# A change to a kernel

A Trainium2 kernel in raw Bass. Each change is traced through the code before it is run; then its result is given, and at the end why.

## The inputs

From the reference program:

~~~python
kernel_name = 'mk_gnn_preln_d1_gnn_r8_a7d820'
~~~

The reference program's inputs, by name, type and shape:

~~~text
x: float32 [18750, 64]
src: int32 [318750]
dst: int32 [318750]
edge_weight1: float32 [318750, 1]
L0_gnn_nbW0: float32 [64, 64]
L0_gnn_nbb0: float32 [64]
L0_gnn_selfW0: float32 [64, 64]
L0_gnn_selfb0: float32 [64]
L0_gnn_attW0: float32 [128, 1]
L0_gnn_attb0: float32 [1]
L0_gnn_nbW1: float32 [64, 64]
L0_gnn_nbb1: float32 [64]
L0_gnn_selfW1: float32 [64, 64]
L0_gnn_selfb1: float32 [64]
L0_gnn_attW1: float32 [128, 1]
L0_gnn_attb1: float32 [1]
~~~

## The kernel

This version passes the check below. Parts that the changes do not touch are left out, as marked.

~~~python
import concourse.bass as bass
from concourse import mybir
from contextlib import ExitStack
N, D, E = 18750, 64, 318750
P = 128
HI = -(-N // P)
NP = P * HI
CH = 8
SE = CH * P
RJ = 3
RP = -(-E // (SE * RJ))
NS = RP * RJ
NC = NS * CH
RW = RJ * SE
EP = NS * SE
PAD_ROW = NP
TABLE_ROWS = NP + P
GAMMA, ZETA = -0.45, 1.05
EPS_NOISE, EPS_DEG, EPS_LN = 1e-7, 1e-6, 1e-5
PIECES = 7
PH = HI // PIECES
PW = PH * D
ZW = TABLE_ROWS * D // P // 8
GH = 3
NG = HI // GH
assert HI % PIECES == 0 and HI % GH == 0 and NG % 2 == 1 and NS % 2 == 0
def build(nc, x, src, dst, noise, params, out):
    f32, bf16, i32, u16 = mybir.dt.float32, mybir.dt.bfloat16, mybir.dt.int32, mybir.dt.uint16
# ... lines 29 to 34 stand in the diff
    tab_d = [[nc.dram_tensor(f"tab_d{L}_{k}", (TABLE_ROWS, D), f32).ap() for k in range(CH)] for L in range(2)]
    ctx = ExitStack()
    with ctx:
        def sb(name, shape, dt):
            return ctx.enter_context(nc.sbuf_tensor(name, shape, dt))
        def sem(name):
            return ctx.enter_context(nc.semaphore(name))
        cur = sb("cur", [P, HI * D], f32)
        work = sb("work", [P, HI * D], f32)
        rowf = sb("rowf", [P, NC], f32)
        lof = sb("lof", [P, NC], f32)
        hif = sb("hif", [P, NC], f32)
        chif = sb("chif", [P, NC], f32)
        coli = sb("coli", [P, NC], i32)
        logit = sb("logit", [P, NC], f32)
        ga = sb("ga", [P, NC], f32)
        gb = sb("gb", [P, NC], f32)
        ones_lo = sb("ones_lo", [P, 2, SE], bf16)
        lo_bc = sb("lo_bc", [P, 2, SE], u16)
        row_bc = sb("row_bc", [P, 2, SE], u16)
        Z = sb("Z", [P, CH * (P + HI)], f32)
        G = sb("G", [P, 2, CH, D], f32)
        Sw = sb("Sw", [P, 2, CH, P], f32)
        Mo = sb("Mo", [P, 2, CH, D], f32)
        zero = sb("zero", [P, ZW], f32)
        iota = sb("iota", [P, HI], f32)
        pid = sb("pid", [P, 1], f32)
        trash = sb("trash", [P, 1], f32)
        ident = sb("ident", [P, P], f32)
        earlier = sb("earlier", [P, P], f32)
        W = [sb(f"W{L}", [D, 2 * D], f32) for L in range(2)]
        bias = [sb(f"bias{L}", [P, 1], f32) for L in range(2)]
        att = [sb(f"att{L}", [P, 2], f32) for L in range(2)]
        attb = [sb(f"attb{L}", [P, 1], f32) for L in range(2)]
        ab = sb("ab", [P, HI, 2], f32)
        abs3 = sb("abs3", [P, 3, 2, HI], bf16)
        abr = sb("abr", [P, 2, HI], f32)
        st = sb("st", [P, 2, PH], f32)
        eps = sb("eps", [P, 2], f32)
        dinv = sb("dinv", [P, HI], f32)
        ridx = sb("ridx", [P, 2, CH], i32)
        cidx = sb("cidx", [P, 2, CH], i32)
        cnt = sb("cnt", [P, CH], f32)
# ... lines 78 to 85 stand in the diff
        Xs = Z[:, 1536:1536 + 2 * GH * D].rearrange("p (s n) -> p s n", s=2)
        X = [work, cur]
# ... lines 88 to 94 stand in the diff
        s_split, s_tp, s_tpe = sem("s_split"), sem("s_tp"), sem("s_tpe")
        s_dve, s_v2a, s_a2v = sem("s_dve"), sem("s_v2a"), sem("s_a2v")
# ... lines 97 to 109 stand in the diff
        s_gat = [sem("s_gat0"), sem("s_gat1")]
        s_tab = [sem(f"s_tab{k}") for k in range(CH)]
        s_tl = [sem("s_tl0"), sem("s_tl1")]
        s_add, s_piece, s_outd = sem("s_add"), sem("s_piece"), [sem("s_outd0"), sem("s_outd1")]
        def wait(eng, semaphore, value):
            if not isinstance(value, int) or value > 0:
                eng.wait_ge(semaphore, value)
        def steps(eng, n, body):
            body(0)
            with eng.Fori(1, n - 1) as i:
                body(i)
            body(n - 1)
# ... lines 122 to 132 left out
        block = ctx.enter_context(nc.Block())
        @block.sync
        def _(sp):
            sp.wait_ge(s_pad, 1)
            rows_dma(sp, src, A[0].bitcast(i32), RW, E, s_row)
            sp.wait_ge(s_pad, 2)
            rows_dma(sp, dst, A[1].bitcast(i32), RW, E, s_col)
            sp.wait_ge(s_pad, 3)
            rows_dma(sp, noise.rearrange("e o -> (e o)"), A[2], RW, E, s_nz)
            for L, (nbW, nbb, selfW, selfb, attW, attbias) in enumerate(params):
                sp.dma_start(W[L][:, 0:D], nbW).then_inc(s_w, 16)
                sp.dma_start(W[L][:, D:2 * D], selfW).then_inc(s_w, 16)
                sp.dma_start(bias[L][0:D, :], nbb.rearrange("(d o) -> d o", o=1)).then_inc(s_w, 16)
                sp.dma_start(bias[L][D:P, :], selfb.rearrange("(d o) -> d o", o=1)).then_inc(s_w, 16)
                sp.wait_ge(s_pad, 4)
# ... lines 148 to 175 stand in the diff
                srcs = [tab_d[L][k][0:NP, :].rearrange("(p f) d -> p (f d)", p=P) for k in range(CH)] + [acc_d] * L
                before = 0 if L == 0 else PIECES * CH
                for i in range(PIECES):
                    for k, s_ in enumerate(srcs):
                        n = before + i * len(srcs) + k
                        if n >= before + 2:
                            sp.wait_ge(s_add, n - 1)
                        sp.dma_start(work[:, (n % 2) * PW:(n % 2 + 1) * PW], s_[:, i * PW:(i + 1) * PW]).then_inc(s_tl[n % 2], 16)
                    if L == 1:
                        sp.wait_ge(s_piece, i + 1)
                        o = work[:, (2 + i % 2) * PW:(3 + i % 2) * PW]
                        a, b = i * PW, (i + 1) * PW
                        full = N // HI
                        tail = (N - full * HI) * D
                        ov = out.rearrange("n d -> (n d)")
                        main = ov[0:full * HI * D].rearrange("(p f) -> p f", f=HI * D)
                        cut = full // 16 * 16
                        sp.dma_start(main[0:cut, a:b], o[0:cut, :]).then_inc(s_outd[i % 2], 16)
                        sp.dma_start(main[cut:full, a:b], o[cut:full, :]).then_inc(s_outd[i % 2], 16)
                        w = min(b, tail) - a
                        if w > 0:
                            sp.dma_start(ov[full * HI * D + a:full * HI * D + a + w].rearrange("(o f) -> o f", o=1), o[full:full + 1, 0:w]).then_inc(s_outd[i % 2], 16)
            for i in (PIECES - 2, PIECES - 1):
                sp.wait_ge(s_outd[i % 2], stored(i))
        @block.gpsimd
        def _(pool):
            pool.iota(iota[:, :], [[1, HI]], base=0, channel_multiplier=0, allow_small_or_imprecise_dtypes=True).then_inc(s_const, 1)
            pool.iota(pid[:, :], [[0, 1]], base=0, channel_multiplier=1, allow_small_or_imprecise_dtypes=True).then_inc(s_const, 1)
            pool.iota(trash[:, :], [[0, 1]], base=NP, channel_multiplier=1, allow_small_or_imprecise_dtypes=True).then_inc(s_const, 1)
            pool.memset(ident[:, :], 0.0).then_inc(s_const, 1)
            pool.memset(earlier[:, :], 1.0).then_inc(s_const, 1)
            pool.memset(zero[:, :], 0.0).then_inc(s_const, 1)
            pool.memset(eps[:, 0:1], EPS_LN).then_inc(s_const, 1)
            pool.memset(eps[:, 1:2], EPS_DEG).then_inc(s_const, 1)
            pool.wait_ge(s_const, 8)
            pool.affine_select(out=ident[:, :], in_=ident[:, :], compare_op=ALU.not_equal, fill=1.0, base=0,
# ... lines 212 to 237 stand in the diff
        def _(act):
            def clear_tables(L):
                for k in range(CH):
                    t = tab_d[L][k].rearrange("(p r) d -> p (r d)", p=P)
                    for i in range(8):
                        act.dma_start(t[:, i * ZW:(i + 1) * ZW], zero[:, :]).then_inc(s_zero[L], 16)
            act.wait_ge(s_const, 8)
            clear_tables(0)
            act.wait_ge(s_v2a, 1)
            act.activation(logit[:, :], ga[:, :], ACT.Ln).then_inc(s_a2v, 1)
            act.activation(gb[:, :], ga[:, :], ACT.Ln, bias=1.0, scale=-1.0).then_inc(s_a2v, 1)
            for p_ in range(PIECES):
# ... lines 250 to 255 stand in the diff
                    n = L * NG + g
                    hT = Z[0:D, slot * 384:(slot + 1) * 384]
                    rT = Z[:, 768 + slot * 384:768 + (slot + 1) * 384]
                    act.wait_ge(s_T, n + 1)
                    act.activation(hT, psG[0:D, slot, 0:384], ACT.Copy).then_inc(s_hT, 1)
                    act.wait_ge(s_mm, n + 1)
                    wait(act, s_sm, n - 1)
                    act.activation(rT, psG[:, 2 + slot, 0:384], ACT.Relu, bias=bias[L][:, 0:1]).then_inc(s_rT, 1)
                def pair(i):
                    for s in range(2):
# ... lines 266 to 285 stand in the diff
            def link(ins):
                chained[0] += 1
                ins.then_inc(s_dve, 1)
                dve.wait_ge(s_dve, chained[0])
            dve.memset(A[0].bitcast(i32), PAD_ROW).then_inc(s_pad, 1)
            dve.memset(A[1].bitcast(i32), N - 1).then_inc(s_pad, 1)
            dve.memset(A[2], 0.5).then_inc(s_pad, 1)
            dve.memset(att[0][:, :], 0.0)
            dve.memset(att[1][:, :], 0.0).then_inc(s_pad, 1)
            def split(a, q, r):
                link(dve.tensor_scalar(q.bitcast(i32), a, 1.0 / HI, None, ALU.mult))
                link(dve.tensor_copy(q, q.bitcast(i32)))
                link(dve.scalar_tensor_tensor(r, q, -float(HI), a, ALU.mult, ALU.add))
                link(dve.scalar_tensor_tensor(q, r, 0.0, q, ALU.is_lt, ALU.subtract))
                link(dve.scalar_tensor_tensor(q, r, float(HI), q, ALU.is_ge, ALU.subtract))
                link(dve.scalar_tensor_tensor(a, q, -float(HI), a, ALU.mult, ALU.add))
            dve.wait_ge(s_row, 48)
            link(dve.tensor_copy(A[0], A[0].bitcast(i32)))
            dve.tensor_copy(U[0], A[0]).then_inc(s_u16, 1)
            split(A[0], B[0], B[2])
# ... lines 306 to 311 stand in the diff
            dve.tensor_copy(B[2][:, 0:1], B[2][:, 0:1]).then_inc(s_split, 1)
            dest = [lof, hif, rowf, chif, gb]
            n = 0
            for a, d in enumerate(dest):
                dv = d[:, :].rearrange("q (p j k) -> q j k p", j=RJ, k=CH)
# ... lines 317 to 324 stand in the diff
            dve.wait_ge(s_tpe, n)
            link(dve.scalar_tensor_tensor(coli[:, :], rowf[:, :], float(HI), chif[:, :], ALU.mult, ALU.add))
            link(dve.scalar_tensor_tensor(rowf[:, :], lof[:, :], float(HI), hif[:, :], ALU.mult, ALU.add))
# ... lines 328 to 333 stand in the diff
            dve.wait_ge(s_const, 10)
            for p_ in range(PIECES):
                def piece(t):
                    return t[:, p_ * PW:(p_ + 1) * PW].rearrange("p (h d) -> p h d", d=D)
                sq = Z[:, 0:PW].rearrange("p (h d) -> p h d", d=D)
                s0, s1 = st[:, 0, :], st[:, 1, :]
                link(dve.tensor_reduce(s0, piece(cur), AX.X, ALU.add))
                link(dve.tensor_scalar(s1, s0, 1.0 / D, None, ALU.mult))
                link(dve.tensor_tensor(piece(work), piece(cur), s1.unsqueeze(2).to_broadcast([P, PH, D]), ALU.subtract))
                link(dve.tensor_tensor(sq, piece(work), piece(work), ALU.mult))
                dve.tensor_reduce(s0, sq, AX.X, ALU.add).then_inc(s_v2a, 1)
                dve.wait_ge(s_a2v, 3 + p_)
                link(dve.reciprocal(s0, s1))
                link(dve.tensor_tensor(piece(work), piece(work), s0.unsqueeze(2).to_broadcast([P, PH, D]), ALU.mult))
                link(dve.tensor_scalar(piece(work), piece(work), 0.0, None, ALU.max))
                link(dve.tensor_tensor(piece(cur), piece(cur), piece(work), ALU.add))
            dve.sem_inc(s_acc, 1)
            for L in range(2):
                base = L * NS
                def stage(g, slot):
                    wait(dve, s_T, L * NG + g - 1)
                    dve.tensor_copy(Xs[:, slot, :], X[L][:, bass.ds(g * (GH * D), GH * D)]).then_inc(s_stg, 1)
                def node_group(g, slot):
                    n = L * NG + g
                    dve.wait_ge(s_sm, n + 1)
                    dve.tensor_copy(ab[:, bass.ds(g * GH, GH), :], psG[:, 4 + slot, 0:2 * GH].rearrange("p (h t) -> p h t", t=2)).then_inc(s_ab, 1)
                def pair(i):
                    for s in range(2):
                        stage(i * 2 + s, s)
                    for s in range(2):
                        node_group(i * 2 + s, s)
# ... lines 365 to 370 stand in the diff
                link(dve.tensor_tensor(abr[:, :, :], abv, abs3[:, 0, :, :], ALU.subtract))
                link(dve.tensor_copy(abs3[:, 1, :, :], abr[:, :, :]))
                link(dve.tensor_tensor(abr[:, :, :], abr[:, :, :], abs3[:, 1, :, :], ALU.subtract))
                dve.tensor_copy(abs3[:, 2, :, :], abr[:, :, :]).then_inc(s_abs, 1)
                def one_hot(t, i):
                    dve.wait_ge(s_lo[t], (base + i + 1) * 16)
                    wait(dve, s_g[t], base + i)
                    dve.tensor_scalar(ones_lo[:, t, :], lo_bc[:, t, :], pid[:, 0:1], None, ALU.is_equal).then_inc(s_oh[t], 1)
                def select(t, i):
                    dve.wait_ge(s_g[t], base + i + 1)
                    wait(dve, s_sel[t], base + i)
                    for k in range(CH):
                        c = i * CH + k
                        ins = dve.scalar_tensor_tensor(
                            junk[t][:, k, :], iota[:, :], (hif, chif)[t][:, bass.ds(c, 1)],
                            psG[:, 3 * t + k // 3, (k % 3) * HI:(k % 3 + 1) * HI], ALU.is_equal, ALU.mult,
                            accum_out=(ga, gb)[t][:, bass.ds(c, 1)])
                    ins.then_inc(s_sel[t], 1)
                def gather(i, last=False):
                    one_hot(1, i)
                    select(0, i)
# ... lines 392 to 425 stand in the diff
                        wait(dve, s_idx, base + t)
                        dve.wait_ge(s_rb[h], ((base // 2) + i + 1) * 16)
                        for k in range(CH):
                            dve.scalar_tensor_tensor(junk2[:, k, :], row_bc[:, h, k * P:(k + 1) * P], rowf[:, bass.ds(c + k, 1)],
                                                     earlier[:, :], ALU.is_equal, ALU.mult, accum_out=cnt[:, k:k + 1])
                        for k in range(CH):
                            wait(dve, s_tab[k], (base + t - 1) * 16)
                        dve.tensor_copy(cidx[:, h, :], coli[:, bass.ds(c, CH)])
                        dve.tensor_scalar(dtmp[:, :], rowf[:, bass.ds(c, CH)], -1.0, trash[:, 0:1], ALU.mult, ALU.add).then_inc(s_cnt, 1)
                        dve.wait_ge(s_cnt, (base + t) * 2 + 1)
# ... lines 436 to 447 stand in the diff
                    S = work[:, (2 + p_ % 2) * PW:(3 + p_ % 2) * PW]
                    if L == 1 and p_ >= 2:
                        dve.wait_ge(s_outd[p_ % 2], stored(p_ - 2))
                    for k in range(parts):
                        n = before + p_ * parts + k
                        dve.wait_ge(s_tl[n % 2], 16 * (n // 2 + 1))
                        T = work[:, (n % 2) * PW:(n % 2 + 1) * PW]
                        if k == 0:
                            ins = dve.tensor_copy(S, T)
                        else:
                            ins = dve.tensor_tensor(S, S, T, ALU.add)
                        ins.then_inc(s_add, 1)
                        dve.wait_ge(s_add, n + 1)
                        if k == CH - 1:
                            Sv = S.rearrange("p (h d) -> p h d", d=D)
                            dv = dinv[:, p_ * PH:(p_ + 1) * PH].unsqueeze(2).to_broadcast([P, PH, D])
# ... lines 464 to 472 left out
        def _(pe):
# ... lines 474 to 476 left out
            for a in (B[0], A[0], B[1], A[1], A[2]):
                for j in range(RJ):
                    for kk in range(2):
                        if n >= 6:
                            pe.wait_ge(s_tpe, n - 5)
                        for k in range(4):
                            f = (j * CH + kk * 4 + k) * P
                            ins = pe.transpose(psG[:, n % 6, k * RP:(k + 1) * RP], a[:, f:f + P], ident[0:RP, 0:RP])
# ... lines 485 to 490 stand in the diff
                    for s in range(slots):
                        g = i * 2 + s
                        pe.wait_ge(s_stg, L * NG + g + 1)
                        for b in range(GH):
                            ins = pe.transpose(psG[0:D, s, b * P:(b + 1) * P], Xs[:, s, b * D:(b + 1) * D], ident[:, :])
                        ins.then_inc(s_T, 1)
                    for s in range(slots):
                        n = L * NG + i * 2 + s
                        pe.wait_ge(s_hT, n + 1)
                        wait(pe, s_rT, n - 1)
                        pe.matmul(psG[:, 2 + s, 0:384], W[L][:, :], Z[0:D, s * 384:(s + 1) * 384], start=True, stop=True).then_inc(s_mm, 1)
                    for s in range(slots):
                        n = L * NG + i * 2 + s
                        pe.wait_ge(s_rT, n + 1)
                        wait(pe, s_ab, n - 1)
                        rT = Z[:, 768 + s * 384:768 + (s + 1) * 384]
                        for b in range(GH):
                            ins = pe.matmul(psG[:, 4 + s, 2 * b:2 * b + 2], rT[:, b * P:(b + 1) * P], att[L][:, :], start=True, stop=True)
                        ins.then_inc(s_sm, 1)
                steps(pe, NG // 2, pair)
                pair(NG // 2, 1)
                pe.wait_ge(s_abs, L + 1)
                def gather(i):
                    for t in range(2):
                        pe.wait_ge(s_oh[t], base + i + 1)
                        wait(pe, s_sel[t], base + i)
                        for k in range(CH):
                            for m in range(3):
# ... lines 519 to 542 stand in the diff
    import numpy as _np
    import concourse.bacc as _bacc
    from concourse import mybir as _mybir
    from concourse.bass_utils import run_bass_kernel_spmd as _run
    nc = _bacc.Bacc("TRN2", target_bir_lowering=False, num_devices=1)
    arrays, args = {}, []
    for name in _INS:
        a = _np.ascontiguousarray(inputs[name])
        arrays[f"in_{name}_dram"] = a
        args.append(nc.dram_tensor(f"in_{name}_dram", a.shape, _mybir.dt.from_np(a.dtype), kind="ExternalInput").ap())
    out = nc.dram_tensor("out_0_dram", (N, D), _mybir.dt.float32, kind="ExternalOutput").ap()
# ... lines 554 to 556 left out
~~~

## The check

Each version is built for the chip and then run in the instruction-level simulator with its race detector on. The run must end, and the outputs must be finite and agree with the reference within bounds. A version can fail by a data race, a semaphore race, a deadlock, NaN or inf, wrong values, a read of memory that it has not written, or a refusal by the build. The simulator fills memory that was never written with NaN and refuses most reads of bytes that still belong to an earlier tile. The race detector takes semaphore waits and drains, with what follows from them, as order. Queue order serves between TensorE's matmuls and transposes, except in the row-tile case below; on another engine it does not order a compute instruction's write after an earlier compute instruction's read, whatever the distance. It also counts as data races, when nothing orders them, two engines on one PSUM bank and 32-partition quadrant, reads included; two matmuls from different row tiles of one tiling mode into one bank and quadrant; and two Pool instructions in which different Q7 cores both read or both write the same 16 partitions, the cores being counted from each operand's start partition. A wait on an engine's compute instruction covers its earlier compute instructions. Most reads of SBUF or PSUM bytes last written under another tensor's name are refused, padding included.

## Change 1, to the kernel above

~~~diff
--- before.py
+++ after.py
@@ -29,6 +29,9 @@
     ALU, ACT, AX = mybir.AluOpType, mybir.ActivationFunctionType, mybir.AxisListType
     row_d = nc.dram_tensor("row_d", (EP,), u16).ap()
     rlo_d = nc.dram_tensor("rlo_d", (EP,), u16).ap()
+    crel_d = nc.dram_tensor("crel_d", (EP,), u16).ap()
+    base_d = nc.dram_tensor("base_d", (NS,), i32).ap()
+    b_d = [nc.dram_tensor(f"b_d{L}", (NP, 1), f32).ap() for L in range(2)]
     clo_d = nc.dram_tensor("clo_d", (EP,), u16).ap()
     acc_d = nc.dram_tensor("acc_d", (P, HI * D), f32).ap()
     y_d = [nc.dram_tensor(f"y_d{L}", (NP, D), f32).ap() for L in range(2)]
@@ -78,8 +81,14 @@
         dtmp = sb("dtmp", [P, CH], f32)
         psG = ctx.enter_context(nc.psum_tensor("psG", [P, 6, 512], f32))
         psR = ctx.enter_context(nc.psum_tensor("psR", [P, 512], f32))
-        OA = Z[:, 0:CH * P].rearrange("p (k n) -> p k n", k=CH)
-        OB = Z[:, CH * P:CH * (P + HI)].rearrange("p (k n) -> p k n", k=CH)
+        bt = sb("bt", [P, HI], f32)
+        bw = sb("bw", [P, 2], f32)
+        yw = sb("yw", [P, 2, D], f32)
+        bases = sb("bases", [1, NS], i32)
+        span = sb("span", [P, 3, RJ], f32)
+        wide = sb("wide", [P, 2], f32)
+        local = sb("local", [P, 1], i32)
+        OC = Z[:, 0:2 * SE].rearrange("p (h n) -> p h n", h=2)
         junk = [t.rearrange("p (k n) -> p k n", k=CH) for t in
                 (Sw[:, :, :, :].rearrange("p a k n -> p (a k n)")[:, 0:CH * HI], Z[:, 0:CH * HI])]
         junk2 = sb("junk2", [P, CH, P], f32)
@@ -88,7 +97,10 @@
         Y = [cur, work]
         A = [work[0:RP, i * RW:(i + 1) * RW] for i in range(3)]
         B = [cur[0:RP, i * RW:(i + 1) * RW] for i in range(3)]
-        U = [t[0:RP, 0:RW // 2].bitcast(u16) for t in (logit, ga, gb)]
+        U = [t[0:RP, 0:RW // 2].bitcast(u16) for t in (logit, ga, gb, rowf)]
+        OB = [t[:, 0:2 * CH * HI].rearrange("p (h k n) -> p h k n", h=2, k=CH) for t in Y]
+        OAw = [t[:, 2400:2400 + 2 * SE].rearrange("p (h k n) -> p h k n", h=2, k=CH) for t in Y]
+        OA = [t[:, 4480:4480 + SE].bitcast(bf16).rearrange("p (h k n) -> p h k n", h=2, k=CH) for t in Y]
         s_pad, s_const, s_w, s_x = sem("s_pad"), sem("s_const"), sem("s_w"), sem("s_x")
         s_row, s_col, s_nz = sem("s_row"), sem("s_col"), sem("s_nz")
         s_u16, s_scr = sem("s_u16"), sem("s_scr")
@@ -97,13 +109,18 @@
         s_acc, s_accd = sem("s_acc"), sem("s_accd")
         s_stg = sem("s_stg")
         s_T, s_hT, s_mm, s_rT, s_sm, s_ab = (sem(n) for n in ("s_T", "s_hT", "s_mm", "s_rT", "s_sm", "s_ab"))
-        s_abs = sem("s_abs")
+        s_abs, s_mask = sem("s_abs"), sem("s_mask")
         s_lo = [sem("s_lo_r"), sem("s_lo_c")]
         s_oh = [sem("s_oh_r"), sem("s_oh_c")]
         s_g = [sem("s_g_r"), sem("s_g_c")]
         s_sel = [sem("s_sel_r"), sem("s_sel_c")]
+        s_ob = sem("s_ob")
         s_oab, s_acm, s_R = sem("s_oab"), sem("s_acm"), sem("s_R")
         s_y, s_yd = sem("s_y"), sem("s_yd")
+        s_oaw = sem("s_oaw")
+        s_span, s_wide, s_local, s_basd, s_bases, s_bt, s_btd = (sem(n) for n in ("s_span", "s_wide", "s_local", "s_basd", "s_bases", "s_bt", "s_btd"))
+        s_rl, s_cb, s_bw, s_cb2, s_yw = ([sem(f"{n}{h}") for h in range(2)] for n in ("s_rl", "s_cb", "s_bw", "s_cb2", "s_yw"))
+        s_oc, s_ge, s_gev = sem("s_oc"), sem("s_ge"), sem("s_gev")
         s_zero = [sem("s_zero0"), sem("s_zero1")]
         s_rb = [sem("s_rb0"), sem("s_rb1")]
         s_cnt, s_idx, s_sw, s_pm, s_mo = (sem(n) for n in ("s_cnt", "s_idx", "s_sw", "s_pm", "s_mo"))
@@ -148,28 +165,67 @@
                 sp.dma_start(att[L][0:D, 0:1], attW[0:D, :]).then_inc(s_w, 16)
                 sp.dma_start(att[L][D:P, 1:2], attW[D:2 * D, :]).then_inc(s_w, 16)
                 sp.dma_start(attb[L][:, :], attbias.rearrange("(a o) -> a o", o=1).to_broadcast([P, 1])).then_inc(s_w, 16)
-            for n, d in enumerate((row_d, rlo_d, clo_d)):
+            for n, (d, u) in enumerate(((row_d, U[0]), (rlo_d, U[1]), (crel_d, U[3]), (clo_d, U[2]))):
                 sp.wait_ge(s_u16, n + 1)
-                sp.dma_start(d.rearrange("(p f) -> p f", p=RP), U[n]).then_inc(s_scr, 16)
+                sp.dma_start(d.rearrange("(p f) -> p f", p=RP), u).then_inc(s_scr, 16)
+            sp.wait_ge(s_span, 1)
+            sp.dma_start(base_d.rearrange("(p j) -> p j", p=RP), span[0:RP, 2, :].bitcast(i32)).then_inc(s_basd, 16)
+            sp.wait_ge(s_basd, 16)
+            sp.dma_start(bases[:, :], base_d.rearrange("(o n) -> o n", o=1)).then_inc(s_bases, 16)
             sp.wait_ge(s_split, 4)
             rows_dma(sp, xv, cur, HI * D, N * D, s_x)
             sp.wait_ge(s_acc, 1)
             sp.dma_start(acc_d, cur[:, :]).then_inc(s_accd, 16)
-            sp.wait_ge(s_scr, 48)
+            sp.wait_ge(s_scr, 64)
+            sp.wait_ge(s_bases, 16)
+            sp.wait_ge(s_local, 1)
+            is_local = sp.value_load(local[0:1, 0:1], min_val=0, max_val=1)
+            def window(t):
+                return sp.value_load(bases[0:1, bass.ds(t, 1)], min_val=0, max_val=NP - P)
+            def spread(d, t):
+                return d[bass.ds(t * SE, SE)].rearrange("(o f) -> o f", o=1).to_broadcast([P, SE])
             for L in range(2):
                 base = L * NS
+                sp.wait_ge(s_bt, L + 1)
+                sp.dma_start(b_d[L].rearrange("(p f) o -> p (f o)", p=P), bt[:, :]).then_inc(s_btd, 16)
+                sp.wait_ge(s_btd, 16 * (L + 1))
                 def load_lo(i):
                     for t, d in enumerate((rlo_d, clo_d)):
                         wait(sp, s_oh[t], base + i)
                         sp.dma_start(lo_bc[:, t, :], d[bass.ds(i * SE, SE)].rearrange("(o f) -> o f", o=1).to_broadcast([P, SE])).then_inc(s_lo[t], 16)
-                steps(sp, NS, load_lo)
+                def load_lo_local(i):
+                    for h in range(2):
+                        t = i * 2 + h
+                        wait(sp, s_oh[0], base + t - 1)
+                        sp.dma_start(lo_bc[:, h, :], spread(rlo_d, t)).then_inc(s_rl[h], 16)
+                        wait(sp, s_oh[1], base + t - 1)
+                        sp.dma_start(row_bc[:, h, :], spread(crel_d, t)).then_inc(s_cb[h], 16)
+                        wait(sp, s_g[1], base + t - 1)
+                        sp.dma_start(bw[:, h:h + 1], b_d[L][bass.ds(window(t), P), :]).then_inc(s_bw[h], 16)
+                with sp.If(is_local):
+                    steps(sp, NS // 2, load_lo_local)
+                with sp.Else():
+                    steps(sp, NS, load_lo)
                 sp.wait_ge(s_y, L + 1)
                 sp.dma_start(y_d[L].rearrange("(p f) d -> p (f d)", p=P), Y[L][:, :]).then_inc(s_yd, 16)
                 def load_row(i):
                     for h in range(2):
                         wait(sp, s_sw, base + i * 2 + h - 1)
                         sp.dma_start(row_bc[:, h, :], row_d[bass.ds((i * 2 + h) * SE, SE)].rearrange("(o f) -> o f", o=1).to_broadcast([P, SE])).then_inc(s_rb[h], 16)
-                steps(sp, NS // 2, load_row)
+                def load_row_local(i):
+                    for h in range(2):
+                        t = i * 2 + h
+                        wait(sp, s_sw, base + t - 1)
+                        sp.dma_start(row_bc[:, h, :], spread(row_d, t)).then_inc(s_rb[h], 16)
+                        wait(sp, s_oc, base + t - 1)
+                        sp.dma_start(lo_bc[:, h, :], spread(crel_d, t)).then_inc(s_cb2[h], 16)
+                        wait(sp, s_ge, base + t - 1)
+                        sp.dma_start(yw[:, h, :], y_d[L][bass.ds(window(t), P), :]).then_inc(s_yw[h], 16)
+                sp.wait_ge(s_yd, 16 * (L + 1))
+                with sp.If(is_local):
+                    steps(sp, NS // 2, load_row_local)
+                with sp.Else():
+                    steps(sp, NS // 2, load_row)
                 for k in range(CH):
                     sp.wait_ge(s_tab[k], 16 * NS * (L + 1))
                 sp.wait_ge(s_yd, 16 * (L + 1))
@@ -212,26 +268,42 @@
                                pattern=[[-1, P]], channel_multiplier=1).then_inc(s_const, 1)
             pool.affine_select(out=earlier[:, :], in_=earlier[:, :], compare_op=ALU.is_gt, fill=0.0, base=0,
                                pattern=[[-1, P]], channel_multiplier=1).then_inc(s_const, 1)
+            pool.wait_ge(s_span, 2)
+            pool.partition_all_reduce(wide[:, 1:2], wide[:, 0:1], P, bass.bass_isa.ReduceOp.max).then_inc(s_wide, 1)
+            pool.wait_ge(s_local, 1)
+            is_local = pool.value_load(local[0:1, 0:1], min_val=0, max_val=1)
             for L in range(2):
                 base = L * NS
                 pool.wait_ge(s_yd, 16 * (L + 1))
                 pool.wait_ge(s_zero[L], 16 * CH * 8)
+                def add_messages(i, h):
+                    t = i * 2 + h
+                    pool.wait_ge(s_mo, base + t + 1)
+                    for k in range(CH):
+                        wait(pool, s_tab[k], (base + t) * 16)
+                        pool.nop(nofuse=True)
+                        pool.indirect_dma_start(
+                            out=tab_d[L][k], out_offset=bass.IndirectOffsetOnAxis(ap=ridx[:, h, k:k + 1], axis=0),
+                            in_=Mo[:, h, k, :], in_offset=None, compute_op=ALU.add).then_inc(s_tab[k], 16)
+                def body_local(i):
+                    for h in range(2):
+                        pool.wait_ge(s_idx, base + i * 2 + h + 1)
+                        add_messages(i, h)
                 def body(i):
                     for h in range(2):
                         t = i * 2 + h
                         pool.wait_ge(s_idx, base + t + 1)
                         wait(pool, s_pm, base + t - 1)
+                        pool.nop(nofuse=True)
                         for k in range(CH):
                             pool.indirect_dma_start(
                                 out=G[:, h, k, :], out_offset=None, in_=y_d[L],
                                 in_offset=bass.IndirectOffsetOnAxis(ap=cidx[:, h, k:k + 1], axis=0)).then_inc(s_gat[h], 16)
-                        pool.wait_ge(s_mo, base + t + 1)
-                        for k in range(CH):
-                            wait(pool, s_tab[k], (base + t) * 16)
-                            pool.indirect_dma_start(
-                                out=tab_d[L][k], out_offset=bass.IndirectOffsetOnAxis(ap=ridx[:, h, k:k + 1], axis=0),
-                                in_=Mo[:, h, k, :], in_offset=None, compute_op=ALU.add).then_inc(s_tab[k], 16)
-                steps(pool, NS // 2, body)
+                        add_messages(i, h)
+                with pool.If(is_local):
+                    steps(pool, NS // 2, body_local)
+                with pool.Else():
+                    steps(pool, NS // 2, body)
             for k in range(CH):
                 pool.wait_ge(s_tab[k], 16 * NS * 2)
         @block.scalar
@@ -250,6 +322,8 @@
                 act.wait_ge(s_v2a, 2 + p_)
                 act.activation(st[:, 1, :], st[:, 0, :], ACT.Sqrt, bias=eps[:, 0:1], scale=1.0 / D).then_inc(s_a2v, 1)
             act.wait_ge(s_w, 16 * 14)
+            act.wait_ge(s_local, 1)
+            is_local = act.value_load(local[0:1, 0:1], min_val=0, max_val=1)
             for L in range(2):
                 base = L * NS
                 def node_group(g, slot):
@@ -266,20 +340,50 @@
                         node_group(i * 2 + s, s)
                 steps(act, NG // 2, pair)
                 node_group(NG - 1, 0)
+                def col_values(i):
+                    for h in range(2):
+                        t = i * 2 + h
+                        act.wait_ge(s_g[1], base + t + 1)
+                        act.activation(gb[:, bass.ds(t * CH, CH)], psR[:, h * CH:(h + 1) * CH], ACT.Copy).then_inc(s_sel[1], 1)
+                with act.If(is_local):
+                    steps(act, NS // 2, col_values)
+                with act.Else():
+                    act.nop()
                 act.wait_ge(s_v2a, 2 + PIECES + 2 * L)
                 act.activation(gb[:, :], ga[:, :], ACT.Sigmoid).then_inc(s_a2v, 1)
+                act.wait_ge(s_mask, L + 1)
+                def weigh(i):
+                    for h in range(2):
+                        t = i * 2 + h
+                        act.wait_ge(s_oab, base + t + 1)
+                        wait(act, s_acm, base + t - 1)
+                        for k in range(CH):
+                            act.activation(OAw[L][:, h, k, :], OA[L][:, h, k, :], ACT.Copy,
+                                           scale=ga[:, bass.ds(t * CH + k, 1)]).then_inc(s_oaw, 1)
+                steps(act, NS // 2, weigh)
                 act.wait_ge(s_v2a, 3 + PIECES + 2 * L)
                 act.activation(dinv[:, :], abr[:, 0, :], ACT.Sqrt).then_inc(s_a2v, 1)
                 if L == 0:
                     clear_tables(1)
+                def messages(i, h):
+                    t = i * 2 + h
+                    act.wait_ge(s_pm, base + t + 1)
+                    for k in range(CH):
+                        wait(act, s_tab[k], (base + t - 1) * 16)
+                    act.activation(Mo[:, h, :, :].rearrange("p k d -> p (k d)"), psG[:, h, :], ACT.Copy).then_inc(s_mo, 1)
                 def body(i):
                     for h in range(2):
-                        t = i * 2 + h
-                        act.wait_ge(s_pm, base + t + 1)
-                        for k in range(CH):
-                            wait(act, s_tab[k], (base + t - 1) * 16)
-                        act.activation(Mo[:, h, :, :].rearrange("p k d -> p (k d)"), psG[:, h, :], ACT.Copy).then_inc(s_mo, 1)
-                steps(act, NS // 2, body)
+                        messages(i, h)
+                def body_local(i):
+                    for h in range(2):
+                        act.wait_ge(s_ge, base + i * 2 + h + 1)
+                        wait(act, s_pm, base + i * 2 + h - 1)
+                        act.activation(G[:, h, :, :].rearrange("p k d -> p (k d)"), psG[:, 2 + h, :], ACT.Copy).then_inc(s_gev, 1)
+                        messages(i, h)
+                with act.If(is_local):
+                    steps(act, NS // 2, body_local)
+                with act.Else():
+                    steps(act, NS // 2, body)
         @block.vector
         def _(dve):
             chained = [0]
@@ -306,6 +410,16 @@
             dve.tensor_copy(U[1], B[0]).then_inc(s_u16, 1)
             dve.wait_ge(s_col, 48)
             link(dve.tensor_copy(A[1], A[1].bitcast(i32)))
+            cols = A[1].rearrange("p (j e) -> p j e", j=RJ)
+            link(dve.memset(wide[:, :], 0.0))
+            link(dve.tensor_reduce(span[0:RP, 0, :], cols, AX.X, ALU.min))
+            link(dve.tensor_scalar(span[0:RP, 0, :], span[0:RP, 0, :], float(NP - P), None, ALU.min))
+            link(dve.tensor_reduce(span[0:RP, 1, :], cols, AX.X, ALU.max))
+            link(dve.tensor_tensor(span[0:RP, 1, :], span[0:RP, 1, :], span[0:RP, 0, :], ALU.subtract))
+            dve.tensor_copy(span[0:RP, 2, :].bitcast(i32), span[0:RP, 0, :]).then_inc(s_span, 1)
+            dve.tensor_reduce(wide[0:RP, 0:1], span[0:RP, 1, :], AX.X, ALU.max).then_inc(s_span, 1)
+            dve.tensor_tensor(U[3].rearrange("p (j e) -> p j e", j=RJ), cols, span[0:RP, 0, :].unsqueeze(2).to_broadcast([RP, RJ, SE]), ALU.subtract).then_inc(s_u16, 1)
+            dve.wait_ge(s_u16, 3)
             split(A[1], B[1], B[2])
             dve.tensor_copy(U[2], B[1]).then_inc(s_u16, 1)
             dve.wait_ge(s_nz, 48)
@@ -317,8 +431,8 @@
                 for j in range(RJ):
                     for kk in range(2):
                         dve.wait_ge(s_tp, n + 1)
-                        if a == 4 and j == 0 and kk == 0:
-                            dve.wait_ge(s_scr, 48)
+                        if a == 2 and j == 0 and kk == 0:
+                            dve.wait_ge(s_scr, 64)
                         dve.tensor_copy(dv[:, j, 4 * kk:4 * kk + 4, :],
                                         psG[:, n % 6, 0:4 * RP].rearrange("q (k p) -> q k p", k=4)).then_inc(s_tpe, 1)
                         n += 1
@@ -328,6 +442,10 @@
             dve.tensor_scalar(ga[:, :], gb[:, :], EPS_NOISE, 1.0 - EPS_NOISE, ALU.max, ALU.min).then_inc(s_v2a, 1)
             dve.wait_ge(s_a2v, 2)
             link(dve.tensor_tensor(logit[:, :], logit[:, :], gb[:, :], ALU.subtract))
+            dve.wait_ge(s_wide, 1)
+            dve.tensor_scalar(local[:, :], wide[:, 1:2], float(P - 1), None, ALU.is_le).then_inc(s_local, 1)
+            dve.wait_ge(s_local, 1)
+            is_local = dve.value_load(local[0:1, 0:1], min_val=0, max_val=1)
             link(dve.memset(cur[96:P, :], 0.0))
             dve.sem_inc(s_split, 3)
             dve.wait_ge(s_x, 48)
@@ -365,6 +483,7 @@
                 steps(dve, NG // 2, pair)
                 stage(NG - 1, 0)
                 node_group(NG - 1, 0)
+                dve.tensor_copy(bt[:, :], ab[:, :, 1]).then_inc(s_bt, 1)
                 dve.wait_ge(s_ab, NG * (L + 1))
                 abv = ab[:, :, :].rearrange("p h t -> p t h")
                 link(dve.tensor_copy(abs3[:, 0, :, :], abv))
@@ -392,34 +511,65 @@
                     if not last:
                         one_hot(0, i + 1)
                     select(1, i)
-                one_hot(0, 0)
-                with dve.Fori(0, NS - 1) as i:
-                    gather(i)
-                gather(NS - 1, True)
+                def row_one_hot(i, h):
+                    dve.wait_ge(s_rl[h], (base // 2 + i + 1) * 16)
+                    wait(dve, s_g[0], base + i * 2 + h - 1)
+                    dve.tensor_scalar(ones_lo[:, h, :], lo_bc[:, h, :], pid[:, 0:1], None, ALU.is_equal).then_inc(s_oh[0], 1)
+                def gather_local(i, last=False):
+                    for h in range(2):
+                        t = i * 2 + h
+                        if not (last and h == 1):
+                            row_one_hot(i + h, 1 - h)
+                        dve.wait_ge(s_cb[h], (base // 2 + i + 1) * 16)
+                        wait(dve, s_g[1], base + t - 1)
+                        dve.tensor_scalar(OC[:, h, :], row_bc[:, h, :], pid[:, 0:1], None, ALU.is_equal).then_inc(s_oh[1], 1)
+                        dve.wait_ge(s_g[0], base + t + 1)
+                        wait(dve, s_sel[0], base + t)
+                        for k in range(CH):
+                            c = t * CH + k
+                            ins = dve.scalar_tensor_tensor(
+                                junk[0][:, k, :], iota[:, :], hif[:, bass.ds(c, 1)],
+                                psG[:, 3 * h + k // 3, (k % 3) * HI:(k % 3 + 1) * HI], ALU.is_equal, ALU.mult,
+                                accum_out=ga[:, bass.ds(c, 1)])
+                        ins.then_inc(s_sel[0], 1)
+                with dve.If(is_local):
+                    row_one_hot(0, 0)
+                    gather_local(0)
+                    with dve.Fori(1, NS // 2 - 1) as i:
+                        gather_local(i)
+                    gather_local(NS // 2 - 1, True)
+                with dve.Else():
+                    one_hot(0, 0)
+                    with dve.Fori(0, NS - 1) as i:
+                        gather(i)
+                    gather(NS - 1, True)
+                dve.wait_ge(s_sel[0], base + NS)
                 dve.wait_ge(s_sel[1], base + NS)
                 link(dve.scalar_tensor_tensor(ga[:, :], ga[:, :], attb[L][:, 0:1], gb[:, :], ALU.add, ALU.add))
                 dve.tensor_tensor(ga[:, :], ga[:, :], logit[:, :], ALU.add).then_inc(s_v2a, 1)
                 dve.wait_ge(s_a2v, 3 + PIECES + 2 * L)
                 link(dve.tensor_scalar(ga[:, :], gb[:, :], ZETA - GAMMA, GAMMA, ALU.mult, ALU.add))
-                link(dve.tensor_scalar(ga[:, :], ga[:, :], 0.0, 1.0, ALU.max, ALU.min))
+                dve.tensor_scalar(ga[:, :], ga[:, :], 0.0, 1.0, ALU.max, ALU.min).then_inc(s_mask, 1)
+                dve.wait_ge(s_mask, L + 1)
+                if L == 0:
+                    dve.wait_ge(s_accd, 16)
                 def scatter(i):
-                    for k in range(CH):
-                        n = (base + i) * CH + k
-                        c = i * CH + k
-                        wait(dve, s_acm, n - CH + 1)
-                        dve.tensor_scalar(OA[:, k, :], iota[:, 0:P], lof[:, bass.ds(c, 1)], ga[:, bass.ds(c, 1)], ALU.is_equal, ALU.mult)
-                        dve.tensor_scalar(OB[:, k, :], iota[:, :], hif[:, bass.ds(c, 1)], None, ALU.is_equal).then_inc(s_oab, 1)
-                steps(dve, NS, scatter)
+                    for h in range(2):
+                        t = i * 2 + h
+                        wait(dve, s_acm, base + t - 1)
+                        dve.tensor_tensor(OA[L][:, h, :, :], iota[:, 0:P].unsqueeze(1).to_broadcast([P, CH, P]),
+                                          lof[:, bass.ds(t * CH, CH)].unsqueeze(2).to_broadcast([P, CH, P]), ALU.is_equal).then_inc(s_oab, 1)
+                        dve.tensor_tensor(OB[L][:, h, :, :], iota[:, :].unsqueeze(1).to_broadcast([P, CH, HI]),
+                                          hif[:, bass.ds(t * CH, CH)].unsqueeze(2).to_broadcast([P, CH, HI]), ALU.is_equal).then_inc(s_ob, 1)
+                steps(dve, NS // 2, scatter)
                 dve.wait_ge(s_R, L + 1)
                 dve.tensor_scalar(abr[:, 0, :], psR[:, 0:HI], EPS_DEG, None, ALU.add).then_inc(s_v2a, 1)
                 dve.wait_ge(s_a2v, 4 + PIECES + 2 * L)
                 link(dve.reciprocal(abr[:, 1, :], dinv[:, :]))
                 link(dve.tensor_scalar(dinv[:, :], abr[:, 1, :], 0.0, 10.0, ALU.max, ALU.min))
-                if L == 0:
-                    dve.wait_ge(s_accd, 16)
                 dve.tensor_tensor(Y[L][:, :].rearrange("p (h d) -> p h d", d=D), X[L][:, :].rearrange("p (h d) -> p h d", d=D),
                                   dinv[:, :].unsqueeze(2).to_broadcast([P, HI, D]), ALU.mult).then_inc(s_y, 1)
-                def body(i):
+                def body(i, by_window):
                     for h in range(2):
                         t = i * 2 + h
                         c = t * CH
@@ -436,12 +586,19 @@
                         dve.scalar_tensor_tensor(dtmp[:, :], cnt[:, :], 1.0, dtmp[:, :], ALU.min, ALU.mult).then_inc(s_cnt, 1)
                         dve.wait_ge(s_cnt, (base + t) * 2 + 2)
                         dve.tensor_tensor(ridx[:, h, :], dtmp[:, :], rowf[:, bass.ds(c, CH)], ALU.add).then_inc(s_idx, 1)
+                        if by_window:
+                            dve.wait_ge(s_cb2[h], (base // 2 + i + 1) * 16)
+                            wait(dve, s_ge, base + t - 1)
+                            dve.tensor_scalar(OC[:, h, :], lo_bc[:, h, :], pid[:, 0:1], None, ALU.is_equal).then_inc(s_oc, 1)
                         wait(dve, s_pm, base + t - 1)
                         for k in range(CH):
                             ins = dve.tensor_scalar(Sw[:, h, k, :], row_bc[:, h, k * P:(k + 1) * P], rowf[:, bass.ds(c + k, 1)],
                                                     ga[:, bass.ds(c + k, 1)], ALU.is_equal, ALU.mult)
                         ins.then_inc(s_sw, 1)
-                steps(dve, NS // 2, body)
+                with dve.If(is_local):
+                    steps(dve, NS // 2, lambda i: body(i, True))
+                with dve.Else():
+                    steps(dve, NS // 2, lambda i: body(i, False))
                 parts = CH + L
                 before = 0 if L == 0 else PIECES * CH
                 for p_ in range(PIECES):
@@ -485,6 +642,8 @@
                         ins.then_inc(s_tp, 1)
                         n += 1
             pe.wait_ge(s_w, 16 * 14)
+            pe.wait_ge(s_local, 1)
+            is_local = pe.value_load(local[0:1, 0:1], min_val=0, max_val=1)
             for L in range(2):
                 base = L * NS
                 def pair(i, slots=2):
@@ -519,24 +678,60 @@
                                 ins = pe.matmul(psG[:, 3 * t + k // 3, (k % 3) * HI:(k % 3 + 1) * HI],
                                                 ones_lo[:, t, k * P:(k + 1) * P], abs3[:, m, t, :], start=m == 0, stop=m == 2)
                         ins.then_inc(s_g[t], 1)
-                steps(pe, NS, gather)
+                def gather_local(i):
+                    for h in range(2):
+                        t = i * 2 + h
+                        pe.wait_ge(s_oh[0], base + t + 1)
+                        wait(pe, s_sel[0], base + t - 1)
+                        for k in range(CH):
+                            for m in range(3):
+                                ins = pe.matmul(psG[:, 3 * h + k // 3, (k % 3) * HI:(k % 3 + 1) * HI],
+                                                ones_lo[:, h, k * P:(k + 1) * P], abs3[:, m, 0, :], start=m == 0, stop=m == 2)
+                        ins.then_inc(s_g[0], 1)
+                        pe.wait_ge(s_oh[1], base + t + 1)
+                        pe.wait_ge(s_bw[h], (base // 2 + i + 1) * 16)
+                        wait(pe, s_sel[1], base + t - 1)
+                        for k in range(CH):
+                            ins = pe.matmul(psR[:, h * CH + k:h * CH + k + 1], OC[:, h, k * P:(k + 1) * P], bw[:, h:h + 1], start=True, stop=True)
+                        ins.then_inc(s_g[1], 1)
+                with pe.If(is_local):
+                    steps(pe, NS // 2, gather_local)
+                with pe.Else():
+                    steps(pe, NS, gather)
+                pe.wait_ge(s_sel[1], base + NS)
                 pe.matmul(psR[:, 0:HI], zero[:, 0:P], zero[:, 0:HI], start=True, stop=False)
                 def scatter(i):
-                    for k in range(CH):
-                        pe.wait_ge(s_oab, (base + i) * CH + k + 1)
-                        pe.matmul(psR[:, 0:HI], OA[:, k, :], OB[:, k, :], start=False, stop=False).then_inc(s_acm, 1)
-                steps(pe, NS, scatter)
+                    for h in range(2):
+                        t = i * 2 + h
+                        pe.wait_ge(s_ob, base + t + 1)
+                        for k in range(CH):
+                            pe.wait_ge(s_oaw, (base + t) * CH + k + 1)
+                            ins = pe.matmul(psR[:, 0:HI], OAw[L][:, h, k, :], OB[L][:, h, k, :], start=False, stop=False)
+                        ins.then_inc(s_acm, 1)
+                steps(pe, NS // 2, scatter)
                 pe.matmul(psR[:, 0:HI], zero[:, 0:P], zero[:, 0:HI], start=False, stop=True).then_inc(s_R, 1)
-                def body(i):
-                    for h in range(2):
-                        t = i * 2 + h
+                def body(i, by_window):
+                    for h in range(2):
+                        t = i * 2 + h
+                        if by_window:
+                            pe.wait_ge(s_oc, base + t + 1)
+                            pe.wait_ge(s_yw[h], (base // 2 + i + 1) * 16)
+                            wait(pe, s_gev, base + t - 1)
+                            for k in range(CH):
+                                ins = pe.matmul(psG[:, 2 + h, k * D:(k + 1) * D], OC[:, h, k * P:(k + 1) * P], yw[:, h, :], start=True, stop=True)
+                            ins.then_inc(s_ge, 1)
+                            pe.wait_ge(s_gev, base + t + 1)
+                        else:
+                            pe.wait_ge(s_gat[h], (base // 2 + i + 1) * 16 * CH)
                         pe.wait_ge(s_sw, base + t + 1)
-                        pe.wait_ge(s_gat[h], (base // 2 + i + 1) * 16 * CH)
                         wait(pe, s_mo, base + t - 1)
                         for k in range(CH):
                             ins = pe.matmul(psG[:, h, k * D:(k + 1) * D], Sw[:, h, k, :], G[:, h, k, :], start=True, stop=True)
                         ins.then_inc(s_pm, 1)
-                steps(pe, NS // 2, body)
+                with pe.If(is_local):
+                    steps(pe, NS // 2, lambda i: body(i, True))
+                with pe.Else():
+                    steps(pe, NS // 2, lambda i: body(i, False))
 _PARAMS = ['nbW', 'nbb', 'selfW', 'selfb', 'attW', 'attb']
 _INS = ['x', 'src', 'dst', 'edge_weight1'] + [f'L0_gnn_{p}{L}' for L in range(2) for p in _PARAMS]
 def kernel(**inputs):
~~~

### Trace

1. Hunks in order.
 - DRAM scratch: adds `crel_d`, `base_d`, `b_d`.
 - SBUF: adds `bt`, `bw`, `yw`, `bases`, `span`, `wide`, `local`. `OC` takes Z columns 0..2047.
 - Views: `U` gains `rowf`. `OB`, `OAw` and `OA` move into `Y[L]`.
 - Semaphores: s_mask, s_ob, s_oaw, s_span to s_btd, the s_rl to s_yw pairs, s_oc, s_ge, s_gev.
 - SP: four scratch stores, window bases, `b_d` store, local loads under `If`.
 - Pool: all-reduce of `wide`, gathers only in the non-local branch.
 - ACT: `col_values` (psR to gb), `weigh`, `body_local`.
 - DVE: span statistics, `local`, `bt` copy, local gather, batched scatter, `by_window`.
 - PE: local gather into psG and psR, scatter from `OAw`, window matmuls into psG banks 2 and 3.

2. Constants: HI=147, NP=18816, RP=104, NS=312, NC=2496, RW=3072, PW=1344, NG=49. `OC` needs 2048 of the 2200 floats in Z. In `Y[L]`, `OB` covers 0..2351, `OAw` 2400..4447 and `OA` 4480..5503, inside 9408 and disjoint.

3. Does SBUF still fit?
 - `cur` and `work`: 75264 bytes. The eight NC-wide tensors: 79872. Sum 155136.
 - `ones_lo`, `lo_bc`, `row_bc`: 12288. Z 8800, G 4096, Sw 8192, Mo 4096, zero 4736, `junk2` 4096. Sum 201440.
 - iota 588, ident and earlier 1024, W 1024, ab 1176, abs3 1764, abr 1176, st 168, dinv 588, and about 240 of small tiles. Sum about 209188.
 - New tiles: 588+8+512+1248+36+8+4 = 2404. Total about 211592.
 The Trainium skill's SBUF page gives about 208 KiB usable. About 1,200 bytes remain, and rounding every tile to 32 bytes costs under 500. It fits.

4. Scratch stores. SP waits `s_u16` for 1, 2, 3, 4 in the order U[0], U[1], U[3], U[2], and DVE increments in that order. U[3] lies in `rowf`, which is written at `a == 2`, and `dve.wait_ge(s_scr, 64)` now stands there, before gb at `a == 4`. Does `split(A[1], ...)` overwrite `cols` while U[3] is being formed? `dve.wait_ge(s_u16, 3)` closes that.

5. Window setup. `wide` is cleared on 128 partitions, then rows 0..103 are written, each statistic linked before use. Pool waits `s_span` 2, and DVE waits `s_wide` 1 before it forms `local`. Every engine waits `s_local` before its `value_load`. `bases` is read after `s_bases` 16, itself behind `s_basd` 16. Superblock t = 3p + j matches `(p j)`. No cycle appears: SP's `s_span` wait needs `s_row` and `s_col`, both issued earlier on SP.

6. The `bt` copy. The lines run:
 `node_group(NG - 1, 0)`
 `dve.tensor_copy(bt[:, :], ab[:, :, 1]).then_inc(s_bt, 1)`
 `dve.wait_ge(s_ab, NG * (L + 1))`
 Which completed writes of `ab` stand before the read? Group g writes `ab` heads 3g..3g+2 and increments `s_ab`. For L=0 the last group is 48: DVE waits `s_sm` 49, then writes heads 144..146. PE's matmuls for n=48 first waited `s_ab` 47, so the 49th `s_sm` proves groups 0..46 complete. Groups 47 and 48, heads 141..146, have no wait behind them. The copy reads all 147 heads, column 1 included.

7. Can DVE's queue order stand in for that wait? The Trainium skill's VectorE page says the drain between instructions is not a data-visibility fence: a same-engine read after a write, without a semaphore between, was measured reading stale data in the tail. The last writer is the instruction directly in front, and its bytes are the tail of `ab`. The check orders by waits and drains, and queue order serves only between TensorE instructions. The wait that would cover it, `s_ab` 49, comes one line later and protects only `abs3`. At L=1 the same holds with n=97: 96 proven by PE's wait would be needed, but only `s_ab` 96 is needed for n=97 minus 1, so the count is checked next.

8. Correction of the L=1 figures: n=1*49+48=97 and PE waits `s_ab` 96, which proves writes 0..95; writes 96 and 97 remain. For L=0 the same formula, n=48, gives `s_ab` 47, writes 0..46. Both layers leave the last two groups unordered. This is a data race on `ab`, in straight-line code outside every `If`.

9. Local gather, psR. `psR` is one 2 KiB bank. PE step t writes `psR[:, h*CH+k ...]` after `wait(pe, s_sel[1], base + t - 1)`. ACT's read of step t−1 increments `s_sel[1]` to base+t. At t=1 PE needs 0, so its matmuls into columns 8..15 may run while ACT reads columns 0..7 of step 0. `s_oh[1]` and `s_bw` carry nothing from ACT's read. The Trainium skill's PSUM page says a different address in one bank and quadrant still collides. At t=150 the wait is for 149, again leaving step 149's read open, and the last step, 311, is alike. If `is_local` is 1, this is a second race. The input's locality is not printed.

10. Scatter. `OA` slot h at t waits `s_acm` t−1, so step t−2's matmuls ended, and they followed ACT's eight `s_oaw` increments of that step. `weigh` waits `s_oab`, and PE waits `s_ob` and `s_oaw` 8t+k+1. `OAw` reuse waits `s_acm` too. The acc_d store from `cur` is covered by the moved `s_accd` wait.

11. Local loads progress: DVE at t first needs `s_rl` for t+1. SP reaches that load after `crel` t (needs `s_oh[1]` t−1) and `bw` t (needs `s_g[1]` t−1), all already met. In the message phase PE writes bank 2+h after `s_gev` t−1, and ACT reads the other bank. This closes by bank.

12. Pool's `add_messages` and both branches keep the `s_mo` and `s_tab` waits, so table accumulation is still serialised per table.

13. Weighing: the `bt` copy is met on either branch and every schedule, since no wait covers heads 141..146. The psR bank overlap comes later and only on the local branch. Both belong to the same class. The forecast is a data race, first on `ab` at the `bt` copy of layer 0.

Verdict before the run: it fails with a data race (chance of passing: 4 in 100).

### Result

The version failed with a data race.

~~~text
RaceCondition: Single-core race (core 0)
READ(ab) without proper synchronization with prior op WRITE(ab) which is DVE instruction #228, but this READ is only synchronized with DVE instructions through #227.
Prior Instruction I-3861 : DVE TensorCopy wait:S[s_sm]>=49 out=[dt.float32@ab_set+288:[[294, 128], [1, 6]]] in=[dt.float32@psG_set+2048:[[3072, 128], [1, 6]]]  update:S[s_ab]++1
Current Instruction I-3862 : DVE TensorCopy out=[dt.float32@bt_set:[[147, 128], [1, 147]]] in=[dt.float32@ab_set+1:[[294, 128], [2, 147]]]  update:S[s_bt]++1
~~~

## Trying a fix

Steps 6 to 8 found this: I-3862 reads all of `ab`, while the writer I-3861 (#228, `s_sm` 49, offset 288) is unwaited; coverage ends at #227. The read must follow the `s_ab` wait. Step 9's `psR` overlap likewise needs `s_sel[1]` one higher.

~~~diff
--- before.py
+++ after.py
@@ -484,6 +484,6 @@
                 stage(NG - 1, 0)
                 node_group(NG - 1, 0)
+                dve.wait_ge(s_ab, NG * (L + 1))
                 dve.tensor_copy(bt[:, :], ab[:, :, 1]).then_inc(s_bt, 1)
-                dve.wait_ge(s_ab, NG * (L + 1))
                 abv = ab[:, :, :].rearrange("p h t -> p t h")
                 link(dve.tensor_copy(abs3[:, 0, :, :], abv))
@@ -691,5 +691,5 @@
                         pe.wait_ge(s_oh[1], base + t + 1)
                         pe.wait_ge(s_bw[h], (base // 2 + i + 1) * 16)
-                        wait(pe, s_sel[1], base + t - 1)
+                        wait(pe, s_sel[1], base + t)
                         for k in range(CH):
                             ins = pe.matmul(psR[:, h * CH + k:h * CH + k + 1], OC[:, h, k * P:(k + 1) * P], bw[:, h:h + 1], start=True, stop=True)
~~~

Waiting for `s_ab` 49 or 98 completes every head before `bt` reads it. Waiting for `s_sel[1]` at base+t ends the ACT read of step t-1 before PE writes `psR` again. That read needs only `s_g[1]` at base+t, already signalled, so no cycle forms. No space changes. The remaining risk is a fault in the newly reached branches, hidden until now, or a build refusal of a left-out kind; the printed slot counts close on recount. Chance of passing: 76 in 100.

The patched version passed the check.

The run confirms that the moved `s_ab` wait closes the reported race, in the simulator and not on a chip. Both hunks cure rather than quiet. "reads all of `ab`" is false: the read takes column 1 of the 147 heads. The `psR` hunk, untested alone, gives up PE's overlap with ACT's read of step t-1; slot 1 in the eighth PSUM bank, unused by the printed tensors, could keep it.

## Why change 1 failed

The check's rule decides: on DVE, a wait or drain orders a read after an earlier write, and queue order does not. Before the change, the `s_ab` wait stood between the last group's write and the first whole-tile reader, `abs3`.

A chip could be exposed too. The Trainium skill's VectorE page reports a trn2 case of a `tensor_copy` reading stale columns in the tail of a tile just written, with no semaphore between. That case read the tail alone, while the `bt` copy reads 144 other heads before the three just written, so it does not show that this copy would read stale data. This kernel was not run on a chip.

The trace in hindsight. Steps 6 and 7 decided it: the missing wait between `node_group(NG - 1, 0)` and the `bt` copy.

Step 7 is false in "only `s_ab` 96 is needed for n=97 minus 1": reading all heads in layer 1 needs 98, the count after write 97.

Steps 6 and 8, and step 13 in its heads 141..146, are false in leaving the last two groups unordered: only the last one is open, group 48 with heads 144..146 in layer 0 and write 97 in layer 1. DVE's `s_sm` 49 wait follows from PE's `s_stg` 49 wait, so the copy of `stage(NG - 1, 0)` is complete, and a wait on an engine's compute instruction covers its earlier compute instructions, group 47's write among them. The message agrees: synchronization reaches the instruction directly before the open write.

Step 9's `psR` overlap was not reached by the failing run. The patched version closes it together with the `ab` race, so its pass does not show whether the overlap would have failed the check. On its local branch, the failing code does leave PE writing columns 8..15 while ACT may read columns 0..7 of the same bank.

To carry over. When a read of a tile is added behind a loop that fills it in pieces, check that a wait or drain that covers the last write of the bytes it reads stands before the new read and not only before the next reader, also when VectorE both writes and reads.
